# A change to a kernel

A Trainium2 kernel in raw Bass for eight cores. Each change is traced through the code before it is run; then its result is given, and at the end why.

## The inputs

From the reference program:

~~~python
kernel_name = 'mk_seq_postln_d1_jaxref_1024_518ee9'
def setup_inputs(seed: int = 0):
    np.random.seed(seed)
    _w = jnp.asarray
    def _L0_attn_setup():
        import jax, jax.numpy as jnp
        import numpy as np
        GAMMA = 0.9
        SCALE_BASE = 512.0
        def _xpos(x, downscale=False):
            B, L, D = x.shape
            half = D // 2
            scale_vec = (jnp.arange(0, D, 2, dtype=jnp.float32) + 0.4 * D) / (1.4 * D)
            power = jnp.arange(L, dtype=jnp.float32) / SCALE_BASE
            scale = scale_vec[None, :] ** power[:, None]
            if downscale:
                scale = 1.0 / scale
            inv_freq = 1.0 / 10000.0 ** (jnp.arange(half, dtype=jnp.float32) / half)
            sinusoid = jnp.arange(L, dtype=jnp.float32)[:, None] * inv_freq[None, :]
            sin = jnp.repeat(jnp.sin(sinusoid) * scale, 2, axis=-1)
            cos = jnp.repeat(jnp.cos(sinusoid) * scale, 2, axis=-1)
            x_even = x[..., 0::2]
            x_odd = x[..., 1::2]
            rot = jnp.stack((-x_odd, x_even), axis=-1).reshape(x.shape)
            return x * cos + rot * sin
        def _get_D(seq_len):
            n = jnp.arange(seq_len, dtype=jnp.float32)[:, None]
            m = jnp.arange(seq_len, dtype=jnp.float32)[None, :]
            D = GAMMA ** jnp.abs(n - m)
            return D
        key = jax.random.key(seed)
        k1, k2, k3, k4 = jax.random.split(key, 4)
        B, L, H, Dh = (8, 2048, 1024, 1024)
        X = jax.random.normal(k1, (B, L, H), dtype=jnp.float32)
        W_Q = jax.random.normal(k2, (H, Dh), dtype=jnp.float32) / H
        W_K = jax.random.normal(k3, (H, Dh), dtype=jnp.float32) / H
        W_V = jax.random.normal(k4, (H, Dh), dtype=jnp.float32) / H
        return {'X': X, 'W_Q': W_Q, 'W_K': W_K, 'W_V': W_V}
    _L0_attn_in = _L0_attn_setup()
    def _L0_ffn_setup():
        import jax, jax.numpy as jnp
        import numpy as np
        D_MODEL = 1024
        D_FF = 4096
        NUM_EXPERTS = 8
        TOP_K = 2
        BATCH = 4
        SEQ = 2048
        key = jax.random.key(seed)
        ks = jax.random.split(key, 8)
        s = 0.02
        x = jax.random.normal(ks[0], (BATCH, SEQ, D_MODEL), dtype=jnp.float32)
        router_w = jax.random.normal(ks[1], (D_MODEL, NUM_EXPERTS), dtype=jnp.float32) * s
        router_b = jnp.zeros((NUM_EXPERTS,), dtype=jnp.float32)
        W1 = jax.random.normal(ks[2], (NUM_EXPERTS, D_MODEL, D_FF), dtype=jnp.float32) * s
        b1 = jnp.zeros((NUM_EXPERTS, D_FF), dtype=jnp.float32)
        W2 = jax.random.normal(ks[3], (NUM_EXPERTS, D_FF, D_MODEL), dtype=jnp.float32) * s
        b2 = jnp.zeros((NUM_EXPERTS, D_MODEL), dtype=jnp.float32)
        return {'x': x, 'router_w': router_w, 'router_b': router_b, 'W1': W1, 'b1': b1, 'W2': W2, 'b2': b2}
    _L0_ffn_in = _L0_ffn_setup()
    _d = {
        "L0_attn_X": _L0_attn_in["X"],
        "L0_attn_W_Q": _L0_attn_in["W_Q"],
        "L0_attn_W_K": _L0_attn_in["W_K"],
        "L0_attn_W_V": _L0_attn_in["W_V"],
        "L0_ffn_router_w": _L0_ffn_in["router_w"],
        "L0_ffn_router_b": _L0_ffn_in["router_b"],
        "L0_ffn_W1": _L0_ffn_in["W1"],
        "L0_ffn_b1": _L0_ffn_in["b1"],
        "L0_ffn_W2": _L0_ffn_in["W2"],
        "L0_ffn_b2": _L0_ffn_in["b2"],
    }
    _x0 = _d["L0_attn_X"]
    _d["L0_attn_X"] = jax.random.normal(jax.random.fold_in(jax.random.key(seed), 1), (8, 4096, 1024), dtype=_x0.dtype)
    del _x0
    return _d
~~~

## The kernel

This version passes the check below. Parts that the changes do not touch are left out, as marked.

~~~python
import contextlib
import numpy as np
import ml_dtypes
import concourse.bass as bass
import concourse.mybir as mybir
from concourse.bass_utils import run_bass_kernel_spmd
F32 = mybir.dt.float32
BF16 = mybir.dt.bfloat16
I32 = mybir.dt.int32
U32 = mybir.dt.uint32
AF = mybir.ActivationFunctionType
ALU = mybir.AluOpType
AX = mybir.AxisListType.X
L = 4096
D = 1024
DC = 8
TC = 32
NQ = 32
DFF = 4096
FC = 32
NE = 8
BAND = 384
GW = 2 * BAND + 128
TT = 256
NTILE = 2 * L // TT + NE - 1
SEG = L
NSLOT = NE * SEG + TT
FAR = 1048576.0
K_IOTA, K_THR, K_TILE, K_BASE, K_COL, K_TOK, K_ONE = 0, 8, 23, 62, 70, 72, 104
K_ALL = 112
GAMMA = 0.9
EPS = 1e-5
def _constants():
# ... lines 34 to 58 left out
    perm = np.concatenate([np.arange(0, D, 2), np.arange(1, D, 2)])
    return cq, sq, ck, sk, g, small, consts, empty, perm
def win_chunks(t):
    return max(0, t - BAND // 128), min(TC, t + 1 + BAND // 128)
# ... lines 63 to 65 left out
    def up(self):
        self.n += 1
        return self.n
def build():
# ... lines 70 to 78 stand in the diff
    sk_d = nc.dram_tensor("sk", [512, L], F32, kind="ExternalInput").ap()
    g_d = nc.dram_tensor("gband", [128, GW], F32, kind="ExternalInput").ap()
    sm_d = nc.dram_tensor("small", [128, 384], BF16, kind="ExternalInput").ap()
    k_d = nc.dram_tensor("consts", [128, K_ALL], F32, kind="ExternalInput").ap()
    empty_d = nc.dram_tensor("empty", [NSLOT, 4], I32, kind="ExternalInput").ap()
    rw_d = nc.dram_tensor("rw", [D, NE], F32, kind="ExternalInput").ap()
    rbb_d = nc.dram_tensor("rbb", [128, NE], F32, kind="ExternalInput").ap()
    wf_d = [nc.dram_tensor(f"wf{j}", [NE * 128, 8192], F32, kind="ExternalInput").ap() for j in range(8)]
# ... lines 87 to 91 left out
    slot_d = nc.dram_tensor("slot_s", [NSLOT, 4], I32, kind="Internal").ap()
# ... lines 93 to 97 left out
        def sb(self, name, shape, dtype):
            self.off = (self.off + 31) & ~31
            t = nc.alloc_sbuf_tensor_at(name, shape, dtype, offset=self.off)
            self.off += int(np.prod(shape[1:])) * (2 if dtype == BF16 else 4)
            assert self.off <= SB_LIMIT, (name, self.off)
            return t
    P = Bump(SB_BASE)
    sm_s = P.sb("sm_s", [128, 384], BF16)
    id_s, below_s, every_s = sm_s[:, 0:128], sm_s[:, 128:256], sm_s[:, 256:384]
    k_s = P.sb("k_s", [128, K_ALL], F32)
    rbb_s = P.sb("rbb_s", [128, NE], F32)
# ... lines 109 to 111 left out
    s1_s = P.sb("s1_s", [128, 16], F32)
    zq_s = P.sb("zq_s", [128, 4], F32)
    mq_s = P.sb("mq_s", [128, 4], F32)
    dq_s = P.sb("dq_s", [128, 4], F32)
    eq_s = P.sb("eq_s", [128, 4], F32)
# ... lines 117 to 141 left out
    sl_s = [P.sb(f"sl{i}", [128, 8], I32) for i in range(5)]
    b1_s = [P.sb(f"b1{i}", [128, FC], F32) for i in range(2)]
    persist_end = P.off
    A = Bump(persist_end)
    kt_s = [A.sb(f"kt{c}", [128, L], BF16) for c in range(DC)]
# ... lines 147 to 172 stand in the diff
    assert Z.off == kv_end
    xg_s = [Z.sb(f"xg{i}", [128, 2 * D], BF16) for i in range(2)]
    ag_s = Z.sb("ag_s", [128, 2 * D], F32)
    h_s = Z.sb("h_s", [128, FC * TT], BF16)
    xT_s = [Z.sb(f"xT{i}", [128, DC * TT], BF16) for i in range(2)]
# ... lines 178 to 180 left out
    psA = nc.alloc_psum_tensor("psA", [128, 1024], F32)
    psA2 = nc.alloc_psum_tensor("psA2", [128, 1024], F32)
    psB = nc.alloc_psum_tensor("psB", [128, 1024], F32)
    psT = nc.alloc_psum_tensor("psT", [128, 1024], BF16)
    psC = nc.alloc_psum_tensor("psC", [128, 512], F32)
    stack = contextlib.ExitStack()
    sem = lambda name: stack.enter_context(nc.semaphore(name))
    with stack:
# ... lines 189 to 196 stand in the diff
        k_ps = sem("k_ps")
        v_ps = sem("v_ps")
        kf_cp = sem("kf_cp")
        v_cp = sem("v_cp")
        k_rot = sem("k_rot")
        dve = sem("dve")
        act = sem("act")
        xq_ld = [sem(f"xq_ld{i}") for i in range(2)]
# ... lines 205 to 212 stand in the diff
        exp_done = sem("exp_done")
        dq_done = sem("dq_done")
        eq_done = sem("eq_done")
        pb_done = sem("pb_done")
        pt_ps = sem("pt_ps")
        pt_cp = sem("pt_cp")
        pv_ps = sem("pv_ps")
        v1_add = sem("v1_add")
# ... lines 221 to 223 left out
        x2k_done = sem("x2k_done")
        x2_ps = sem("x2_ps")
        x2t_cp = sem("x2t_cp")
        x2k_wr = [sem(f"x2k_wr{i}") for i in range(2)]
        sum_wr = [sem(f"sum_wr{i}") for i in range(2)]
        empty_wr = sem("empty_wr")
        r_ps = sem("r_ps")
        lg_up = sem("lg_up")
# ... lines 232 to 236 left out
        base_up = sem("base_up")
# ... lines 238 to 245 left out
        w1_ld = [sem(f"w1_ld{g}") for g in range(4)]
        w2_ld = [sem(f"w2_ld{g}") for g in range(4)]
# ... lines 248 to 254 left out
        yv_done = sem("yv_done")
        out_done = sem("out_done")
# ... lines 257 to 273 stand in the diff
                    e.wait_ge(k_rot, 2 * (idx - 1))
# ... lines 275 to 326 stand in the diff
        def pool_scatter(e, u):
            sl = u % 2
            e.wait_ge(si_done, u + 1)
            e.wait_ge(pay_done, u + 1)
            if u == 0:
                e.wait_ge(empty_wr, 16)
            for k in range(2):
# ... lines 334 to 347 stand in the diff
                    e.dma_start(out=sum_d[u * 128:(u + 1) * 128, :], in_=x2k_t[u % 2][:]).then_inc(sum_wr[u % 2], 16)
                if t >= 3:
                    pool_scatter(e, t - 3)
                for g in range(3):
# ... lines 352 to 361 stand in the diff
        def pool_slots(e, i):
            if i >= 5:
# ... lines 364 to 406 left out
        def pool_sums_in(e, i):
# ... lines 408 to 410 left out
            for h in range(2):
                e.indirect_dma_start(ag_s[:, h * D:(h + 1) * D], None, sum_d,
# ... lines 413 to 422 stand in the diff
                e.wait_ge(x2k_wr[i], 16 * NQ // 2)
                e.wait_ge(sum_wr[i], 16 * NQ // 2)
# ... lines 425 to 428 left out
            pool_slots(e, 1)
            pool_slots(e, 2)
# ... lines 431 to 436 stand in the diff
                    pool_sums_out(e, i - 1)
                pool_sums_in(e, i)
# ... lines 439 to 457 left out
        @block.gpsimd
        def _(e):
# ... lines 460 to 522 stand in the diff
                    mm = e.matmul(psB[:, nb * 512:(nb + 1) * 512], pt_s[:, i * 128:(i + 1) * 128],
                                  v_s[lo + i][:, nb * 512:(nb + 1) * 512],
                                  start=(i == 0), stop=(i == hi - lo - 1))
            mm.then_inc(pv_ps, 1)
        def pe_scores(e, t, q):
            ps = psA if q % 2 == 0 else psA2
            if t == 0 and q < 2:
                e.wait_ge(kf_cp, 64)
                e.wait_ge(v_cp, 32)
                e.wait_ge(k_rot, 64)
            else:
# ... lines 534 to 549 stand in the diff
        def pe_rank(e, u):
            e.wait_ge(oh_done, u + 1)
            e.wait_ge(lg_up, u + 1)
            if u >= 1:
                e.wait_ge(base_up, u)
            e.matmul(psC[:, 8:16], below_s, ohb_s[u % 2][:], start=True, stop=True)
            e.matmul(psC[:, 16:24], every_s, ohb_s[u % 2][:], start=True, stop=True).then_inc(rank_ps, 1)
        def pe_router(e, u):
            e.wait_ge(x2t_cp, u + 1)
# ... lines 559 to 591 stand in the diff
            if 2 * i + h >= 1:
                e.wait_ge(xT_cp, 2 * i + h)
            for c in range(DC):
                tr = e.transpose(psT[:, c * 128:(c + 1) * 128],
                                 xg_s[i % 2][:, h * D + c * 128:h * D + (c + 1) * 128], id_s)
            tr.then_inc(xT_ps, 1)
        def pe_first(e, i, g):
            e.wait_ge(w1_ld[g], 16 * (i + 1))
            for k in range(4):
                n = 16 * i + 4 * g + k
                ps = psA if n % 4 < 2 else psA2
# ... lines 603 to 644 left out
        def _(e):
            pe_kv(e)
# ... lines 647 to 708 stand in the diff
            e.bn_stats(bst_s[:, 6:12], vbuf[:, 512:1024]).then_inc(dve, 1)
# ... lines 710 to 716 left out
            e.tensor_scalar(s1_s[:, 13:14], mv_s[:, 1:2], EPS, None, op0=ALU.add).then_inc(vep_done, 1)
            e.wait_ge(rstd_done, i + 1)
            e.scalar_tensor_tensor(s1_s[:, 12:13], mv_s[:, 0:1], -1.0, s1_s[:, 11:12],
                                   op0=ALU.mult, op1=ALU.mult).then_inc(nmr_done, 1)
        def dve_ln1(e, t):
            e.wait_ge(pv_ps, t + 1)
            e.wait_ge(xr_ld[t % 2], 16 * (t // 2 + 1))
            if t >= 1:
                e.wait_ge(x2k_done, t)
            e.tensor_add(v1_s[:], psB[:], xr_s[t % 2][:]).then_inc(v1_add, 1)
            e.wait_ge(v1_add, t + 1)
            dve_norm(e, v1_s[:], t)
# ... lines 729 to 738 stand in the diff
            e.tensor_tensor(b, mq_s[:, 2:3], mq_s[:, 3:4], ALU.min).then_inc(dve, 1)
# ... lines 740 to 747 stand in the diff
            e.reduce_sum(zz, t4, axis=AX).then_inc(dve, 1)
            e.wait_ge(dve, v.up())
            e.reciprocal(rz, zz).then_inc(dve, 1)
            e.wait_ge(dve, v.up())
            e.tensor_scalar(rq_s[:], eq_s[:], rz, None, op0=ALU.mult).then_inc(dve, 1)
            e.wait_ge(dve, v.up())
            lo, hi = win_chunks(t)
# ... lines 755 to 813 left out
        def dve_place(e, u):
            sl = u % 2
            e.wait_ge(rank_ps, u + 1)
            if u == 0:
                e.tensor_copy(base_s[:], k_s[:, K_BASE:K_BASE + 8]).then_inc(dve, 1)
                e.wait_ge(dve, v.up())
            else:
                e.wait_ge(base_up, u)
            e.tensor_add(pos_s[:], psC[:, 8:16], base_s[:]).then_inc(dve, 1)
            e.wait_ge(dve, v.up())
            e.tensor_add(base_s[:], psC[:, 16:24], base_s[:]).then_inc(base_up, 1)
            for k in range(2):
                e.tensor_mul(pr_s[:, 8 * k:8 * k + 8], oh_s[sl][:, 8 * k:8 * k + 8], pos_s[:]).then_inc(dve, 1)
                v.up()
            e.wait_ge(dve, v.n)
            e.reduce_sum(rk_s[:], pr_s[:].rearrange("p (k x) -> p k x", x=8), axis=AX).then_inc(dve, 1)
            e.wait_ge(dve, v.up())
            if u >= 2:
                e.wait_ge(slot_wr[sl], 32 * (u // 2))
            e.tensor_copy(si_s[sl][:], rk_s[:]).then_inc(si_done, 1)
        def dve_map(e):
# ... lines 835 to 876 left out
            e.tensor_scalar(row_s[:], ei_s[:], 128.0, k_s[:, K_COL:K_COL + 1], op0=ALU.mult, op1=ALU.add).then_inc(dve, 1)
# ... lines 878 to 882 left out
            e.tensor_scalar(st_s[:, 1:NTILE], st_s[:, 1:NTILE], FAR, None, op0=ALU.mult).then_inc(dve, 1)
# ... lines 884 to 908 stand in the diff
            if i >= 2:
                e.wait_ge(h_ps, 16 * (i - 1))
            e.tensor_copy(xT_s[i % 2][:].rearrange("p (c n) -> p c n", n=TT)[:, :, h * 128:(h + 1) * 128],
                          psT[:].rearrange("p (c n) -> p c n", n=128)).then_inc(xT_cp, 1)
# ... lines 913 to 919 left out
        def dve_finish(e, i, j):
            nb, h = j // 2, j % 2
# ... lines 922 to 953 left out
            dve_experts(e)
# ... lines 955 to 966 stand in the diff
            e.wait_ge(act, a_.up())
            if i >= 1:
                e.wait_ge(nmr_done, i)
            e.activation(s1_s[:, 11:12], s1_s[:, 10:11], AF.Exp, scale=-0.5).then_inc(rstd_done, 1)
            e.wait_ge(rstd_done, i + 1)
            e.wait_ge(nmr_done, i + 1)
            e.activation(dst, vbuf, AF.Identity, bias=s1_s[:, 12:13], scale=s1_s[:, 11:12]).then_inc(done, 1)
        def act_exp(e, t, q):
            ps = psA if q % 2 == 0 else psA2
            e.wait_ge(m_done, 4 * t + q + 1)
            if t >= 1 and q == 0:
                e.wait_ge(pb_done, t)
            e.activation(exp_s[:, q * 1024:(q + 1) * 1024], ps[:], AF.Exp, bias=mq_s[:, q:q + 1],
                         accum_out=zq_s[:, q:q + 1]).then_inc(exp_done, 1)
# ... lines 981 to 1028 stand in the diff
            act_norm(e, yv_s[:, h * D:(h + 1) * D], on_s[:, h * D:(h + 1) * D], out_done, NQ + 2 * i + h)
        def act_experts(e):
            for i in range(NTILE):
# ... lines 1032 to 1034 left out
                for fc in range(FC):
                    n, b = 16 * i + fc // 2, fc % 2
                    ps = psA if n % 4 < 2 else psA2
# ... lines 1038 to 1051 left out
def kernel(L0_attn_X, L0_attn_W_Q, L0_attn_W_K, L0_attn_W_V,
           L0_ffn_router_w, L0_ffn_router_b, L0_ffn_W1, L0_ffn_b1,
# ... lines 1054 to 1062 stand in the diff
    w2 = np.asarray(L0_ffn_W2, f32).reshape(NE, 2, 16, 128, 2, 512).transpose(4, 1, 0, 3, 2, 5).reshape(
        4, NE, 128, 16, 512)
    wf = [np.ascontiguousarray(w[j]).reshape(NE * 128, 8192) for w in (w1, w2) for j in range(4)]
    b1 = np.ascontiguousarray(
        np.asarray(L0_ffn_b1, f32).reshape(NE, FC, 128).transpose(0, 2, 1)).reshape(NE * 128, FC)
# ... lines 1068 to 1083 left out
~~~

## The check

Each version is built for the chip and then run in the instruction-level simulator with its race detector on. The run must end, and the outputs must be finite and agree with the reference within bounds. A version can fail by a data race, a semaphore race, a deadlock, NaN or inf, wrong values, a read of memory that it has not written, or a refusal by the build. The simulator fills memory that was never written with NaN and refuses most reads of bytes that still belong to an earlier tile.

## Change 1, to the kernel above

~~~diff
--- before.py
+++ after.py
@@ -70,9 +70,9 @@
     nc = bass.Bass("TRN2", target_bir_lowering=False)
     xt = nc.dram_tensor("xt", [D, L], F32, kind="ExternalInput").ap()
     xtok = nc.dram_tensor("xtok", [L, D], F32, kind="ExternalInput").ap()
-    wq_d = nc.dram_tensor("wq", [D, D], F32, kind="ExternalInput").ap()
-    wk_d = nc.dram_tensor("wk", [D, D], F32, kind="ExternalInput").ap()
-    wv_d = nc.dram_tensor("wv", [D, D], F32, kind="ExternalInput").ap()
+    wq_d = nc.dram_tensor("wq", [128, DC * D], F32, kind="ExternalInput").ap()
+    wk_d = nc.dram_tensor("wk", [4 * 128, 2048], F32, kind="ExternalInput").ap()
+    wv_d = nc.dram_tensor("wv", [2 * 128, 4096], F32, kind="ExternalInput").ap()
     cq_d = nc.dram_tensor("cq", [512, L], F32, kind="ExternalInput").ap()
     sq_d = nc.dram_tensor("sq", [512, L], F32, kind="ExternalInput").ap()
     ck_d = nc.dram_tensor("ck", [512, L], F32, kind="ExternalInput").ap()
@@ -147,26 +147,30 @@
     v_s = [A.sb(f"v{c}", [128, D], BF16) for c in range(TC)]
     kv_end = A.off
     Z = Bump(kv_end)
-    w0_s = Z.sb("w0_s", [128, 2 * DC * D], BF16)
+    wk_s = [Z.sb(f"wk{i}", [128, 2048], BF16) for i in range(4)]
+    wv_s = [Z.sb(f"wv{i}", [128, 4096], BF16) for i in range(2)]
     xsl_s = [Z.sb(f"xsl{i}", [128, DC * 512], BF16) for i in range(2)]
-    kf_s = Z.sb("kf_s", [128, 2048], F32)
+    kr_s = Z.sb("kr_s", [128, 1024], F32)
+    kf_s = [Z.sb("kf0", [128, 1024], F32)]
     cs_s = [Z.sb(f"cs{i}", [128, 1024], F32) for i in range(2)]
+    kf_s.append(Z.sb("kf1", [128, 1024], F32))
     Z = Bump(kv_end)
     wqb_s = Z.sb("wqb_s", [128, DC * D], BF16)
-    xq_s = [Z.sb(f"xq{i}", [128, D], BF16) for i in range(2)]
-    cqs_s = [Z.sb(f"cqs{i}", [128, 512], F32) for i in range(2)]
-    sqs_s = [Z.sb(f"sqs{i}", [128, 512], F32) for i in range(2)]
-    xr_s = [Z.sb(f"xr{i}", [128, D], F32) for i in range(2)]
     exp_s = Z.sb("exp_s", [128, L], BF16)
-    pb_s = Z.sb("pb_s", [128, GW], BF16)
-    qt_s = Z.sb("qt_s", [128, D], BF16)
-    pt_s = Z.sb("pt_s", [128, 7 * 128], BF16)
     v1_s = Z.sb("v1_s", [128, D], F32)
     x2k_t = [Z.sb(f"x2k_t{i}", [128, D], BF16) for i in range(2)]
+    xq_s = [Z.sb(f"xq{i}", [128, D], BF16) for i in range(2)]
+    cqs_s = [Z.sb("cqs0", [128, 512], F32)]
+    sqs_s = [Z.sb("sqs0", [128, 512], F32)]
+    cqs_s.append(Z.sb("cqs1", [128, 512], F32))
+    sqs_s.append(Z.sb("sqs1", [128, 512], F32))
     x2t_t = [Z.sb(f"x2t_t{i}", [128, D], BF16) for i in range(2)]
-    qf_s = Z.sb("qf_s", [128, D], F32)
-    rsc_s = Z.sb("rsc_s", [128, 512], F32)
+    qt_s = [Z.sb(f"qt{i}", [128, D], BF16) for i in range(2)]
+    rsc_s = Z.sb("rsc_s", [128, 1024], F32)
+    pb_s = Z.sb("pb_s", [128, GW], BF16)
+    pt_s = Z.sb("pt_s", [128, 7 * 128], BF16)
     g_s = Z.sb("g_s", [128, GW], F32)
+    xr_s = [Z.sb(f"xr{i}", [128, D], F32) for i in range(2)]
     Z = Bump(persist_end)
     w2_s = [Z.sb(f"w2g{g}", [128, 8192], BF16) for g in range(4)]
     w1_s = [Z.sb(f"w1g{g}", [128, 8192], BF16) for g in range(4)]
@@ -189,8 +193,8 @@
         pre_ld = sem("pre_ld")
         g_ld = sem("g_ld")
         rw_ld = sem("rw_ld")
-        wk_ld = sem("wk_ld")
-        wv_ld = sem("wv_ld")
+        wk_ld = [sem(f"wk_ld{i}") for i in range(4)]
+        wv_ld = [sem(f"wv_ld{i}") for i in range(2)]
         wq_ld = sem("wq_ld")
         xsl_ld = [sem(f"xsl_ld{i}") for i in range(2)]
         cs_ld = [sem(f"cs_ld{i}") for i in range(2)]
@@ -205,8 +209,7 @@
         cqs_ld = [sem(f"cqs_ld{i}") for i in range(2)]
         xr_ld = [sem(f"xr_ld{i}") for i in range(2)]
         q_ps = sem("q_ps")
-        qf_a = sem("qf_a")
-        qf_v = sem("qf_v")
+        q_free = sem("q_free")
         q_rot = sem("q_rot")
         s_ps = sem("s_ps")
         m_done = sem("m_done")
@@ -257,17 +260,12 @@
         sum_up = sem("sum_up")
         out_wr = sem("out_wr")
         block = stack.enter_context(nc.Block())
-        def wait_kv_end(e):
-            e.wait_ge(k_ps, 64)
-            e.wait_ge(v_ps, 32)
-            e.wait_ge(kf_cp, 64)
-            e.wait_ge(v_cp, 32)
-            e.wait_ge(k_rot, 64)
+        def kv_order(tb):
+            idx = range(4 * tb, 4 * tb + 4)
+            if tb in (0, 7):
+                return [("k", i) for i in idx] + [("v", i) for i in idx]
+            return [(kind, i) for i in idx for kind in ("k", "v")]
         def sp_kv(e):
-            e.dma_start(out=sm_s[:], in_=sm_d).then_inc(pre_ld, 16)
-            e.dma_start(out=k_s[:], in_=k_d).then_inc(pre_ld, 16)
-            e.dma_start(out=rbb_s[:], in_=rbb_d).then_inc(pre_ld, 16)
-            e.dma_start(out=slot_d, in_=empty_d).then_inc(empty_wr, 16)
             for idx in range(32):
                 tb, pr, sl = idx // 4, idx % 4, idx % 2
                 if idx >= 2:
@@ -275,52 +273,71 @@
                 row, col = slice(pr * 128, (pr + 1) * 128), slice(tb * 512, (tb + 1) * 512)
                 e.dma_start(out=cs_s[sl][:, 0:512], in_=ck_d[row, col]).then_inc(cs_ld[sl], 16)
                 e.dma_start(out=cs_s[sl][:, 512:1024], in_=sk_d[row, col]).then_inc(cs_ld[sl], 16)
-        def sp_tile_loads(e, t):
+                if idx == 8:
+                    e.dma_start(out=sm_s[:], in_=sm_d).then_inc(pre_ld, 16)
+                    e.dma_start(out=k_s[:], in_=k_d).then_inc(pre_ld, 16)
+                    e.dma_start(out=rbb_s[:], in_=rbb_d).then_inc(pre_ld, 16)
+                    e.dma_start(out=slot_d, in_=empty_d).then_inc(empty_wr, 16)
+        def sp_turns(e, t):
             sl = t % 2
             tok = slice(t * 128, (t + 1) * 128)
             if t >= 2:
-                e.wait_ge(q_rot, 8 * (t - 1))
+                e.wait_ge(q_rot, 2 * (t - 1))
             e.dma_start(out=cqs_s[sl][:].rearrange("p (c n) -> p c n", n=128),
                         in_=cq_d.rearrange("(c p) n -> p c n", p=128)[:, :, tok]).then_inc(cqs_ld[sl], 16)
             e.dma_start(out=sqs_s[sl][:].rearrange("p (c n) -> p c n", n=128),
                         in_=sq_d.rearrange("(c p) n -> p c n", p=128)[:, :, tok]).then_inc(cqs_ld[sl], 16)
+        def sp_rows(e, t):
             if t >= 2:
                 e.wait_ge(v1_add, t - 1)
-            e.dma_start(out=xr_s[sl][:], in_=xtok[tok, :]).then_inc(xr_ld[sl], 16)
+            e.dma_start(out=xr_s[t % 2][:], in_=xtok[t * 128:(t + 1) * 128, :]).then_inc(xr_ld[t % 2], 16)
         def sp_attention(e):
-            wait_kv_end(e)
+            e.wait_ge(v_ps, 28)
+            e.wait_ge(k_ps, 56)
+            sp_turns(e, 0)
+            e.wait_ge(k_rot, 64)
             e.dma_start(out=g_s[:], in_=g_d).then_inc(g_ld, 16)
-            sp_tile_loads(e, 0)
-            sp_tile_loads(e, 1)
+            sp_rows(e, 0)
+            sp_rows(e, 1)
+            e.wait_ge(v_ps, 32)
+            e.wait_ge(k_ps, 64)
+            sp_turns(e, 1)
             for t in range(NQ + 1):
+                if t + 2 < NQ:
+                    sp_turns(e, t + 2)
                 if t >= 1:
                     tok = slice((t - 1) * 128, t * 128)
                     e.wait_ge(x2k_done, t)
                     e.dma_start(out=x2k_d[tok, :], in_=x2k_t[(t - 1) % 2][:]).then_inc(x2k_wr[(t - 1) % 2], 16)
-                if 2 <= t + 1 < NQ:
-                    sp_tile_loads(e, t + 1)
+                    if t + 1 < NQ:
+                        sp_rows(e, t + 1)
         @block.sync
         def _(e):
             sp_kv(e)
             sp_attention(e)
             e.wait_ge(out_wr, 32 * NTILE)
+        def pool_slab(e, tb):
+            if tb >= 2:
+                e.wait_ge(v_ps, 4 * (tb - 1))
+                e.wait_ge(k_ps, 8 * (tb - 1))
+            e.dma_start(out=xsl_s[tb % 2][:].rearrange("p (c n) -> p c n", n=512),
+                        in_=xt.rearrange("(c p) n -> p c n", p=128)[:, :, tb * 512:(tb + 1) * 512]
+                        ).then_inc(xsl_ld[tb % 2], 16)
         def pool_kv(e):
+            pool_slab(e, 0)
+            for i in range(4):
+                e.dma_start(out=wk_s[i][:], in_=wk_d[i * 128:(i + 1) * 128, :]).then_inc(wk_ld[i], 16)
+            for i in range(2):
+                e.dma_start(out=wv_s[i][:], in_=wv_d[i * 128:(i + 1) * 128, :]).then_inc(wv_ld[i], 16)
+            pool_slab(e, 1)
             e.dma_start(out=rwb_s[:].rearrange("p (c e) -> p c e", e=NE),
                         in_=rw_d.rearrange("(c p) e -> p c e", p=128)).then_inc(rw_ld, 16)
-            e.dma_start(out=w0_s[:, 0:DC * D].rearrange("p (c n) -> p c n", n=D),
-                        in_=wk_d.rearrange("(c p) n -> p c n", p=128)).then_inc(wk_ld, 16)
-            e.dma_start(out=w0_s[:, DC * D:2 * DC * D].rearrange("p (c n) -> p c n", n=D),
-                        in_=wv_d.rearrange("(c p) n -> p c n", p=128)).then_inc(wv_ld, 16)
-            for tb in range(8):
-                if tb >= 2:
-                    e.wait_ge(v_ps, 4 * (tb - 1))
-                e.dma_start(out=xsl_s[tb % 2][:].rearrange("p (c n) -> p c n", n=512),
-                            in_=xt.rearrange("(c p) n -> p c n", p=128)[:, :, tb * 512:(tb + 1) * 512]
-                            ).then_inc(xsl_ld[tb % 2], 16)
+            for tb in range(2, 8):
+                pool_slab(e, tb)
         bound = {}
         def pool_tile_load(e, t):
             if t >= 2:
-                e.wait_ge(q_ps, 8 * (t - 1))
+                e.wait_ge(q_ps, t - 1)
             e.dma_start(out=xq_s[t % 2][:].rearrange("p (c n) -> p c n", n=128),
                         in_=xt.rearrange("(c p) n -> p c n", p=128)[:, :, t * 128:(t + 1) * 128]
                         ).then_inc(xq_ld[t % 2], 16)
@@ -334,14 +351,15 @@
                 e.indirect_dma_start(slot_d, bass.IndirectOffsetOnAxis(si_s[sl][:, k:k + 1], 0),
                                      pay_s[sl][:, 4 * k:4 * k + 4], None).then_inc(slot_wr[sl], 16)
         def pool_attention(e):
-            wait_kv_end(e)
-            e.dma_start(out=wqb_s[:].rearrange("p (c n) -> p c n", n=D),
-                        in_=wq_d.rearrange("(c p) n -> p c n", p=128)).then_inc(wq_ld, 16)
+            e.wait_ge(v_ps, 28)
+            e.wait_ge(k_ps, 56)
             pool_tile_load(e, 0)
             pool_tile_load(e, 1)
+            e.wait_ge(k_ps, 64)
+            e.dma_start(out=wqb_s[:], in_=wq_d).then_inc(wq_ld, 16)
             for t in range(NQ + 3):
-                if 2 <= t + 1 < NQ:
-                    pool_tile_load(e, t + 1)
+                if t + 2 < NQ:
+                    pool_tile_load(e, t + 2)
                 if 1 <= t <= NQ:
                     u = t - 1
                     e.wait_ge(x2k_done, u + 1)
@@ -352,10 +370,13 @@
                     if t == 8 * g + 12:
                         e.wait_ge(pv_ps, 8 * g + 11)
                         e.dma_start(out=w1_s[g][:], in_=wf_d[g][0:128, :]).then_inc(w1_ld[g], 16)
-                if t == NQ:
+                if t == NQ - 1:
                     e.wait_ge(s_ps, 4 * NQ)
                     e.dma_start(out=w2_s[0][:], in_=wf_d[4][0:128, :]).then_inc(w2_ld[0], 16)
-            e.wait_ge(q_ps, 8 * NQ)
+                if t == NQ:
+                    e.wait_ge(pv_ps, NQ)
+                    e.dma_start(out=w1_s[3][:], in_=wf_d[3][0:128, :]).then_inc(w1_ld[3], 16)
+            e.wait_ge(q_ps, NQ)
             e.memset(xg_s[0][:], 0.0)
             e.memset(xg_s[1][:], 0.0)
             e.memset(ag_s[:], 0.0).then_inc(zero_done, 1)
@@ -413,10 +434,6 @@
                                      bass.IndirectOffsetOnAxis(sl_s[i % 5][:, 4 * h:4 * h + 1], 0),
                                      bounds_check=bound["token"], oob_is_err=False).then_inc(ag_ld, 16)
         def pool_experts(e):
-            e.wait_ge(pv_ps, NQ)
-            e.dma_start(out=w1_s[3][:], in_=wf_d[3][0:128, :]).then_inc(w1_ld[3], 16)
-            for g in range(1, 4):
-                e.dma_start(out=w2_s[g][:], in_=wf_d[4 + g][0:128, :]).then_inc(w2_ld[g], 16)
             e.wait_ge(map_done, 1)
             for i in range(2):
                 e.wait_ge(slot_wr[i], 32 * NQ // 2)
@@ -431,6 +448,8 @@
             pool_tokens(e, 0)
             pool_biases(e, 0)
             pool_tokens(e, 1)
+            for g in range(1, 4):
+                e.dma_start(out=w2_s[g][:], in_=wf_d[4 + g][0:128, :]).then_inc(w2_ld[g], 16)
             for i in range(NTILE):
                 more = i + 1 < NTILE
                 if i >= 1:
@@ -460,63 +479,72 @@
             pool_kv(e)
             pool_attention(e)
             pool_experts(e)
+        def pe_key(e, idx):
+            tb, pr = idx // 4, idx % 4
+            x = xsl_s[tb % 2]
+            if tb == 0:
+                e.wait_ge(wk_ld[pr], 16)
+            for half in range(2):
+                if idx >= 1:
+                    e.wait_ge(kf_cp, 2 * (idx - 1) + half + 1)
+                for di in range(DC):
+                    mm = e.matmul(psA[:, half * 512:(half + 1) * 512],
+                                  wk_s[pr][:, di * 256 + half * 128: di * 256 + half * 128 + 128],
+                                  x[:, di * 512:(di + 1) * 512],
+                                  start=(di == 0), stop=(di == DC - 1))
+                mm.then_inc(k_ps, 1)
+        def pe_value(e, idx):
+            tb, pr = idx // 4, idx % 4
+            x = xsl_s[tb % 2]
+            ps = psA2 if idx % 2 == 0 else psB
+            if idx >= 2:
+                e.wait_ge(v_cp, idx - 1)
+            for nb in range(2):
+                if idx == 0:
+                    e.wait_ge(wv_ld[nb], 16)
+                for di in range(DC):
+                    mm = e.matmul(ps[:, nb * 512:(nb + 1) * 512],
+                                  x[:, di * 512 + pr * 128: di * 512 + pr * 128 + 128],
+                                  wv_s[nb][:, di * 512:(di + 1) * 512],
+                                  start=(di == 0), stop=(di == DC - 1))
+            mm.then_inc(v_ps, 1)
         def pe_kv(e):
-            for idx in range(32):
-                tb, pr = idx // 4, idx % 4
-                x = xsl_s[tb % 2]
+            for tb in range(8):
                 e.wait_ge(xsl_ld[tb % 2], 16 * (tb // 2 + 1))
-                if idx == 0:
-                    e.wait_ge(wk_ld, 16)
-                for half, do in ((0, pr), (1, pr + 4)):
-                    if idx >= 1:
-                        e.wait_ge(kf_cp, 2 * (idx - 1) + half + 1)
-                    for di in range(DC):
-                        mm = e.matmul(psA[:, half * 512:(half + 1) * 512],
-                                      w0_s[:, di * D + do * 128: di * D + do * 128 + 128],
-                                      x[:, di * 512:(di + 1) * 512],
-                                      start=(di == 0), stop=(di == DC - 1))
-                    mm.then_inc(k_ps, 1)
-                ps = psA2 if idx % 2 == 0 else psB
-                if idx == 0:
-                    e.wait_ge(wv_ld, 16)
-                if idx >= 2:
-                    e.wait_ge(v_cp, idx - 1)
-                for di in range(DC):
-                    for nb in range(2):
-                        mm = e.matmul(ps[:, nb * 512:(nb + 1) * 512],
-                                      x[:, di * 512 + pr * 128: di * 512 + pr * 128 + 128],
-                                      w0_s[:, DC * D + di * D + nb * 512: DC * D + di * D + (nb + 1) * 512],
-                                      start=(di == 0), stop=(di == DC - 1))
-                mm.then_inc(v_ps, 1)
+                for kind, idx in kv_order(tb):
+                    if kind == "k":
+                        pe_key(e, idx)
+                    else:
+                        pe_value(e, idx)
         def pe_q(e, t):
             e.wait_ge(xq_ld[t % 2], 16 * (t // 2 + 1))
             if t == 0:
                 e.wait_ge(wq_ld, 16)
                 e.wait_ge(v_cp, 32)
-            if t >= 2:
-                e.wait_ge(v1_add, t - 1)
+            if t in (1, 2):
+                e.wait_ge(q_free, t)
+            if t >= 3:
+                e.wait_ge(v1_add, t - 2)
             for do in range(DC):
                 for di in range(DC):
                     mm = e.matmul(psB[:, do * 128:(do + 1) * 128],
                                   wqb_s[:, di * D + do * 128: di * D + do * 128 + 128],
                                   xq_s[t % 2][:, di * 128:(di + 1) * 128],
                                   start=(di == 0), stop=(di == DC - 1))
-                mm.then_inc(q_ps, 1)
+            mm.then_inc(q_ps, 1)
         def pe_probs_transpose(e, t):
             lo, hi = win_chunks(t)
             e.wait_ge(pb_done, t + 1)
             if t == 0:
                 e.wait_ge(pre_ld, 48)
-            if t >= 1:
-                e.wait_ge(x2t_cp, t)
+            if t >= 2:
+                e.wait_ge(x2t_cp, t - 1 if t < NQ - 1 else NQ - 1)
             for i in range(hi - lo):
                 tr = e.transpose(psT[:, i * 128:(i + 1) * 128], pb_s[:, i * 128:(i + 1) * 128], id_s)
             tr.then_inc(pt_ps, 1)
         def pe_pv(e, t):
             lo, hi = win_chunks(t)
-            if t + 1 < NQ:
-                e.wait_ge(qf_a, 4 * (t + 2))
-                e.wait_ge(qf_v, 4 * (t + 2))
+            e.wait_ge(q_free, min(t + 3, NQ))
             e.wait_ge(pt_cp, t + 1)
             for i in range(hi - lo):
                 for nb in range(2):
@@ -534,16 +562,16 @@
                 e.wait_ge(exp_done, 4 * t + q - 1)
             for kb in range(2):
                 for di in range(DC):
-                    if q == 0 and kb == 0:
-                        e.wait_ge(q_rot, 8 * t + 2 * (di % 4) + di // 4 + 1)
+                    if q == 0 and kb == 0 and di % 4 == 0:
+                        e.wait_ge(q_rot, 2 * t + di // 4 + 1)
                     mm = e.matmul(ps[:, kb * 512:(kb + 1) * 512],
-                                  qt_s[:, di * 128:(di + 1) * 128],
+                                  qt_s[t % 2][:, di * 128:(di + 1) * 128],
                                   kt_s[di][:, q * 1024 + kb * 512: q * 1024 + (kb + 1) * 512],
                                   start=(di == 0), stop=(di == DC - 1))
             mm.then_inc(s_ps, 1)
         def pe_x2_transpose(e, t):
             e.wait_ge(x2k_done, t + 1)
-            e.wait_ge(pt_cp, t + 1)
+            e.wait_ge(pt_cp, min(t + 2, NQ) if t != NQ - 2 else NQ - 1)
             for c in range(DC):
                 tr = e.transpose(psT[:, c * 128:(c + 1) * 128], x2k_t[t % 2][:, c * 128:(c + 1) * 128], id_s)
             tr.then_inc(x2_ps, 1)
@@ -559,33 +587,39 @@
             if u == 0:
                 e.wait_ge(rw_ld, 16)
             if u >= 1:
-                e.wait_ge(lg_up, u)
-            if u >= 2:
-                e.wait_ge(base_up, u - 1)
+                e.wait_ge(base_up, u)
             for di in range(DC):
                 mm = e.matmul(psC[:, 0:NE], x2t_t[u % 2][:, di * 128:(di + 1) * 128],
                               rwb_s[:, di * NE:(di + 1) * NE], start=(di == 0), stop=(di == DC - 1))
             mm.then_inc(r_ps, 1)
         def pe_attention(e):
-            for t in range(NQ + 2):
-                if t < NQ:
-                    pe_q(e, t)
-                if 1 <= t <= NQ:
+            pe_q(e, 0)
+            for t in range(NQ):
+                pe_scores(e, t, 0)
+                if t + 1 < NQ:
+                    pe_q(e, t + 1)
+                pe_scores(e, t, 1)
+                if t >= 1:
                     pe_probs_transpose(e, t - 1)
+                if t >= 3:
+                    pe_rank(e, t - 3)
+                pe_scores(e, t, 2)
+                if t >= 1:
                     pe_pv(e, t - 1)
-                if t < NQ:
-                    pe_scores(e, t, 0)
-                    pe_scores(e, t, 1)
-                if 1 <= t <= NQ:
-                    pe_x2_transpose(e, t - 1)
-                if t < NQ:
-                    pe_scores(e, t, 2)
                 if t >= 2:
-                    pe_rank(e, t - 2)
-                if 1 <= t <= NQ:
-                    pe_router(e, t - 1)
-                if t < NQ:
-                    pe_scores(e, t, 3)
+                    pe_x2_transpose(e, t - 2)
+                pe_scores(e, t, 3)
+                if t >= 2:
+                    pe_router(e, t - 2)
+            pe_rank(e, NQ - 3)
+            pe_x2_transpose(e, NQ - 2)
+            pe_router(e, NQ - 2)
+            pe_probs_transpose(e, NQ - 1)
+            pe_pv(e, NQ - 1)
+            pe_rank(e, NQ - 2)
+            pe_x2_transpose(e, NQ - 1)
+            pe_router(e, NQ - 1)
+            pe_rank(e, NQ - 1)
         def pe_tokens(e, i, h):
             e.wait_ge(xg_ld[i % 2], 32 * (i // 2 + 1))
             e.wait_ge(x2t_cp, NQ)
@@ -647,62 +681,65 @@
             pe_attention(e)
             pe_experts(e)
         v = Steps()
+        def dve_value(e, idx):
+            ps = psA2 if idx % 2 == 0 else psB
+            e.wait_ge(v_ps, idx + 1)
+            e.tensor_copy(v_s[idx][:], ps[:]).then_inc(v_cp, 1)
+        def dve_key(e, idx):
+            tb, pr, sl = idx // 4, idx % 4, idx % 2
+            ke, ko = kf_s[sl][:, 0:512], kf_s[sl][:, 512:1024]
+            t1, t2 = kr_s[:, 0:512], kr_s[:, 512:1024]
+            col = slice(tb * 512, (tb + 1) * 512)
+            Ct, St = cs_s[sl][:, 0:512], cs_s[sl][:, 512:1024]
+            e.wait_ge(kf_cp, 2 * idx + 2)
+            e.wait_ge(cs_ld[sl], 32 * (idx // 2 + 1))
+            if idx >= 1:
+                e.wait_ge(k_rot, 2 * idx)
+            e.tensor_mul(t1, ke, Ct).then_inc(dve, 1)
+            v.up()
+            e.tensor_mul(t2, ko, St).then_inc(dve, 1)
+            e.wait_ge(dve, v.up())
+            e.tensor_sub(kt_s[pr][:, col], t1, t2).then_inc(k_rot, 1)
+            e.wait_ge(k_rot, 2 * idx + 1)
+            e.tensor_mul(t1, ko, Ct).then_inc(dve, 1)
+            v.up()
+            e.tensor_mul(t2, ke, St).then_inc(dve, 1)
+            e.wait_ge(dve, v.up())
+            e.tensor_add(kt_s[pr + 4][:, col], t1, t2).then_inc(k_rot, 1)
         def dve_kv(e):
-            ke, ko = kf_s[:, 0:512], kf_s[:, 512:1024]
-            t1, t2 = kf_s[:, 1024:1536], kf_s[:, 1536:2048]
-            for idx in range(32):
-                tb, pr, sl = idx // 4, idx % 4, idx % 2
-                ps = psA2 if idx % 2 == 0 else psB
-                col = slice(tb * 512, (tb + 1) * 512)
-                Ct, St = cs_s[sl][:, 0:512], cs_s[sl][:, 512:1024]
-                e.wait_ge(v_ps, idx + 1)
-                e.tensor_copy(v_s[idx][:], ps[:]).then_inc(v_cp, 1)
-                e.wait_ge(kf_cp, 2 * idx + 2)
-                e.wait_ge(cs_ld[sl], 32 * (idx // 2 + 1))
-                if idx >= 1:
-                    e.wait_ge(k_rot, 2 * idx)
-                e.tensor_mul(t1, ke, Ct).then_inc(dve, 1)
-                v.up()
-                e.tensor_mul(t2, ko, St).then_inc(dve, 1)
-                e.wait_ge(dve, v.up())
-                e.tensor_sub(kt_s[pr][:, col], t1, t2).then_inc(k_rot, 1)
-                e.wait_ge(k_rot, 2 * idx + 1)
-                e.tensor_mul(t1, ko, Ct).then_inc(dve, 1)
-                v.up()
-                e.tensor_mul(t2, ke, St).then_inc(dve, 1)
-                e.wait_ge(dve, v.up())
-                e.tensor_add(kt_s[pr + 4][:, col], t1, t2).then_inc(k_rot, 1)
+            for tb in range(8):
+                order = kv_order(tb)
+                if tb not in (0, 7):
+                    order = [order[i ^ 1] for i in range(8)]
+                for kind, idx in order:
+                    if kind == "k":
+                        dve_key(e, idx)
+                    else:
+                        dve_value(e, idx)
         def dve_q(e, t):
-            e.wait_ge(q_ps, 8 * t + 8)
+            sl = t % 2
+            qe, qo = psB[:, 0:512], psB[:, 512:1024]
+            t1, t2 = rsc_s[:, 0:512], rsc_s[:, 512:1024]
+            Ct, St = cqs_s[sl][:], sqs_s[sl][:]
+            e.wait_ge(q_ps, t + 1)
+            e.wait_ge(cqs_ld[sl], 32 * (t // 2 + 1))
+            e.wait_ge(k_rot, 64)
             if t >= 1:
-                e.wait_ge(q_rot, 8 * t)
-            for do in range(4, 8):
-                e.tensor_copy(qf_s[:, do * 128:(do + 1) * 128], psB[:, do * 128:(do + 1) * 128]).then_inc(qf_v, 1)
-            sl = t % 2
-            t1, t2 = rsc_s[:, 0:128], rsc_s[:, 128:256]
-            t3, t4 = rsc_s[:, 256:384], rsc_s[:, 384:512]
-            e.wait_ge(cqs_ld[sl], 32 * (t // 2 + 1))
-            if t >= 1:
-                e.wait_ge(s_ps, 4 * t)
-            for pr in range(4):
-                qe = qf_s[:, pr * 128:(pr + 1) * 128]
-                qo = qf_s[:, (pr + 4) * 128:(pr + 5) * 128]
-                Ct = cqs_s[sl][:, pr * 128:(pr + 1) * 128]
-                St = sqs_s[sl][:, pr * 128:(pr + 1) * 128]
-                e.wait_ge(qf_a, 4 * t + pr + 1)
-                e.wait_ge(qf_v, 4 * t + pr + 1)
-                if 8 * t + 2 * pr >= 1:
-                    e.wait_ge(q_rot, 8 * t + 2 * pr)
-                e.tensor_mul(t1, qe, Ct).then_inc(dve, 1)
-                v.up()
-                e.tensor_mul(t2, qo, St).then_inc(dve, 1)
-                e.wait_ge(dve, v.up())
-                e.tensor_sub(qt_s[:, pr * 128:(pr + 1) * 128], t1, t2).then_inc(q_rot, 1)
-                e.tensor_mul(t3, qo, Ct).then_inc(dve, 1)
-                v.up()
-                e.tensor_mul(t4, qe, St).then_inc(dve, 1)
-                e.wait_ge(dve, v.up())
-                e.tensor_add(qt_s[:, (pr + 4) * 128:(pr + 5) * 128], t3, t4).then_inc(q_rot, 1)
+                e.wait_ge(q_rot, 2 * t)
+            if t >= 2:
+                e.wait_ge(s_ps, 4 * (t - 1))
+            e.tensor_mul(t1, qe, Ct).then_inc(dve, 1)
+            v.up()
+            e.tensor_mul(t2, qo, St).then_inc(dve, 1)
+            e.wait_ge(dve, v.up())
+            e.tensor_sub(qt_s[sl][:, 0:512], t1, t2).then_inc(q_rot, 1)
+            e.wait_ge(q_rot, 2 * t + 1)
+            e.tensor_mul(t1, qo, Ct).then_inc(dve, 1)
+            v.up()
+            e.tensor_mul(t2, qe, St).then_inc(q_free, 1)
+            e.wait_ge(dve, v.n)
+            e.wait_ge(q_free, t + 1)
+            e.tensor_add(qt_s[sl][:, 512:1024], t1, t2).then_inc(q_rot, 1)
         def dve_norm(e, vbuf, i):
             e.bn_stats(bst_s[:, 0:6], vbuf[:, 0:512]).then_inc(dve, 1)
             v.up()
@@ -729,10 +766,11 @@
         def dve_max(e, t, q):
             ps = psA if q % 2 == 0 else psA2
             e.wait_ge(s_ps, 4 * t + q + 1)
+            if t >= 1 and q == 0:
+                e.wait_ge(eq_done, t)
             e.reduce_max(mq_s[:, q:q + 1], ps[:], axis=AX, negate=True).then_inc(m_done, 1)
-        def dve_softmax_tail(e, t):
+        def dve_least(e, t):
             a, b, mn = s1_s[:, 0:1], s1_s[:, 1:2], s1_s[:, 2:3]
-            t4, zz, rz = s1_s[:, 4:8], s1_s[:, 8:9], s1_s[:, 9:10]
             e.wait_ge(m_done, 4 * t + 4)
             e.tensor_tensor(a, mq_s[:, 0:1], mq_s[:, 1:2], ALU.min).then_inc(dve, 1)
             v.up()
@@ -740,8 +778,9 @@
             e.wait_ge(dve, v.up())
             e.tensor_tensor(mn, a, b, ALU.min).then_inc(dve, 1)
             e.wait_ge(dve, v.up())
-            for q in range(4):
-                e.tensor_sub(dq_s[:, q:q + 1], mn, mq_s[:, q:q + 1]).then_inc(dq_done, 1)
+            e.tensor_scalar(dq_s[:], mq_s[:], -1.0, mn, op0=ALU.mult, op1=ALU.add).then_inc(dq_done, 1)
+        def dve_probs(e, t):
+            t4, zz, rz = s1_s[:, 4:8], s1_s[:, 8:9], s1_s[:, 9:10]
             e.wait_ge(eq_done, t + 1)
             e.tensor_mul(t4, zq_s[:], eq_s[:]).then_inc(dve, 1)
             e.wait_ge(dve, v.up())
@@ -884,25 +923,33 @@
             e.wait_ge(dve, v.up())
             e.tensor_add(wix_s[:, 1:NTILE], st_s[:, 1:NTILE], row_s[:, 1:NTILE]).then_inc(map_done, 1)
         def dve_attention(e):
-            wait_kv_end(e)
-            for t in range(NQ + 3):
-                if t < NQ:
-                    dve_q(e, t)
-                    if t >= 1:
-                        dve_ln1(e, t - 1)
-                    dve_max(e, t, 0)
-                if 2 <= t < NQ + 2:
-                    dve_choose(e, t - 2)
-                if t < NQ:
-                    dve_max(e, t, 1)
+            dve_q(e, 0)
+            for t in range(NQ):
+                if t >= 1:
+                    dve_least(e, t - 1)
+                if t >= 3:
+                    dve_choose(e, t - 3)
+                if t >= 1:
+                    dve_probs(e, t - 1)
+                dve_max(e, t, 0)
+                if t + 1 < NQ:
+                    dve_q(e, t + 1)
+                dve_max(e, t, 1)
                 if t >= 3:
                     dve_place(e, t - 3)
-                if t < NQ:
-                    dve_max(e, t, 2)
-                    dve_max(e, t, 3)
-                    dve_softmax_tail(e, t)
-                if t == NQ:
+                dve_max(e, t, 2)
+                if t >= 1:
                     dve_ln1(e, t - 1)
+                dve_max(e, t, 3)
+            dve_least(e, NQ - 1)
+            dve_choose(e, NQ - 3)
+            dve_probs(e, NQ - 1)
+            dve_place(e, NQ - 3)
+            dve_choose(e, NQ - 2)
+            dve_ln1(e, NQ - 1)
+            dve_place(e, NQ - 2)
+            dve_choose(e, NQ - 1)
+            dve_place(e, NQ - 1)
             dve_map(e)
         def dve_tokens(e, i, h):
             e.wait_ge(xT_ps, 2 * i + h + 1)
@@ -955,12 +1002,12 @@
         a_ = Steps()
         def act_kv(e):
             for idx in range(32):
-                if idx >= 1:
-                    e.wait_ge(k_rot, 2 * idx)
+                if idx >= 2:
+                    e.wait_ge(k_rot, 2 * (idx - 1))
                 for half in range(2):
                     e.wait_ge(k_ps, 2 * idx + half + 1)
                     cols = slice(half * 512, (half + 1) * 512)
-                    e.copy(kf_s[:, cols], psA[:, cols]).then_inc(kf_cp, 1)
+                    e.copy(kf_s[idx % 2][:, cols], psA[:, cols]).then_inc(kf_cp, 1)
         def act_norm(e, vbuf, dst, done, i):
             e.wait_ge(vep_done, i + 1)
             e.activation(s1_s[:, 10:11], s1_s[:, 13:14], AF.Ln).then_inc(act, 1)
@@ -981,48 +1028,53 @@
         def act_choose(e, u):
             e.wait_ge(nd_done, u + 1)
             e.activation(ga_s[:, 1:2], ga_s[:, 0:1], AF.Exp).then_inc(e2_done, 1)
+        def act_rest(e, t):
+            e.wait_ge(dq_done, t + 1)
+            e.wait_ge(exp_done, 4 * t + 4)
+            e.activation(eq_s[:], dq_s[:], AF.Exp).then_inc(eq_done, 1)
+        def act_probs_copy(e, u):
+            lo, hi = win_chunks(u)
+            e.wait_ge(pt_ps, u + 1)
+            if u >= 1:
+                e.wait_ge(pv_ps, u)
+            e.copy(pt_s[:, 0:(hi - lo) * 128], psT[:, 0:(hi - lo) * 128]).then_inc(pt_cp, 1)
+        def act_x2t_copy(e, u):
+            e.wait_ge(x2_ps, u + 1)
+            if u >= 2:
+                e.wait_ge(r_ps, u - 1)
+            e.copy(x2t_t[u % 2][:], psT[:]).then_inc(x2t_cp, 1)
+        def act_ln1(e, u):
+            e.wait_ge(v1_add, u + 1)
+            if u >= 2:
+                e.wait_ge(x2k_wr[u % 2], 16 * (u // 2))
+                e.wait_ge(sum_wr[u % 2], 16 * (u // 2))
+                e.wait_ge(x2_ps, u - 1)
+            act_norm(e, v1_s[:], x2k_t[u % 2][:], x2k_done, u)
         def act_attention(e):
-            for t in range(NQ + 2):
-                if t < NQ:
-                    if t >= 1:
-                        e.wait_ge(q_rot, 8 * t)
-                    e.wait_ge(q_ps, 8 * t + 4)
-                    for do in range(4):
-                        e.copy(qf_s[:, do * 128:(do + 1) * 128], psB[:, do * 128:(do + 1) * 128]).then_inc(qf_a, 1)
-                if 1 <= t <= NQ:
-                    u = t - 1
-                    lo, hi = win_chunks(u)
-                    e.wait_ge(pt_ps, u + 1)
-                    if u >= 1:
-                        e.wait_ge(pv_ps, u)
-                    e.copy(pt_s[:, 0:(hi - lo) * 128], psT[:, 0:(hi - lo) * 128]).then_inc(pt_cp, 1)
-                    if t == NQ:
-                        act_choose(e, t - 2)
-                    e.wait_ge(v1_add, u + 1)
-                    if u >= 2:
-                        e.wait_ge(x2k_wr[u % 2], 16 * (u // 2))
-                        e.wait_ge(sum_wr[u % 2], 16 * (u // 2))
-                        e.wait_ge(x2_ps, u - 1)
-                    act_norm(e, v1_s[:], x2k_t[u % 2][:], x2k_done, u)
-                if t < NQ:
-                    act_exp(e, t, 0)
-                    if t >= 2:
-                        act_choose(e, t - 2)
-                    act_exp(e, t, 1)
-                if 1 <= t <= NQ:
-                    u = t - 1
-                    e.wait_ge(x2_ps, u + 1)
-                    if u >= 2:
-                        e.wait_ge(r_ps, u - 1)
-                    e.copy(x2t_t[u % 2][:], psT[:]).then_inc(x2t_cp, 1)
-                if t < NQ:
-                    act_exp(e, t, 2)
-                    act_exp(e, t, 3)
-                    e.wait_ge(dq_done, 4 * t + 4)
-                    e.wait_ge(exp_done, 4 * t + 4)
-                    e.activation(eq_s[:], dq_s[:], AF.Exp).then_inc(eq_done, 1)
-                if t == NQ + 1:
-                    act_choose(e, t - 2)
+            for t in range(NQ):
+                if t >= 1:
+                    act_exp(e, t - 1, 3)
+                    act_rest(e, t - 1)
+                if t >= 3:
+                    act_choose(e, t - 3)
+                act_exp(e, t, 0)
+                if t >= 1:
+                    act_probs_copy(e, t - 1)
+                act_exp(e, t, 1)
+                act_exp(e, t, 2)
+                if t >= 2:
+                    act_x2t_copy(e, t - 2)
+                if t >= 1:
+                    act_ln1(e, t - 1)
+            act_exp(e, NQ - 1, 3)
+            act_rest(e, NQ - 1)
+            act_choose(e, NQ - 3)
+            act_x2t_copy(e, NQ - 2)
+            act_probs_copy(e, NQ - 1)
+            act_choose(e, NQ - 2)
+            act_ln1(e, NQ - 1)
+            act_x2t_copy(e, NQ - 1)
+            act_choose(e, NQ - 1)
         def act_tile_norm(e, i, h):
             if h == 0 and i >= 1:
                 e.wait_ge(out_wr, 32 * i)
@@ -1054,9 +1106,12 @@
            L0_ffn_W2, L0_ffn_b2):
     cq, sq, ck, sk, g, small, consts, empty, perm = _constants()
     f32 = np.float32
-    wq_p = np.ascontiguousarray(np.asarray(L0_attn_W_Q, f32)[:, perm])
-    wk_p = np.ascontiguousarray(np.asarray(L0_attn_W_K, f32)[:, perm])
-    wv = np.ascontiguousarray(np.asarray(L0_attn_W_V, f32))
+    wq_p = np.ascontiguousarray(
+        np.asarray(L0_attn_W_Q, f32)[:, perm].reshape(DC, 128, D).transpose(1, 0, 2)).reshape(128, DC * D)
+    wk_p = np.ascontiguousarray(
+        np.asarray(L0_attn_W_K, f32)[:, perm].reshape(DC, 128, 2, 4, 128).transpose(3, 1, 0, 2, 4)).reshape(512, 2048)
+    wv = np.ascontiguousarray(
+        np.asarray(L0_attn_W_V, f32).reshape(DC, 128, 2, 512).transpose(2, 1, 0, 3)).reshape(256, 4096)
     rbb = np.ascontiguousarray(np.broadcast_to(
         np.asarray(L0_ffn_router_b, f32)[None, :], (128, NE)))
     w1 = np.asarray(L0_ffn_W1, f32).reshape(NE, DC, 128, 4, 1024).transpose(3, 0, 2, 1, 4)
~~~

### Trace

1. Hunks in order.
 - `wq/wk/wv` are repacked on the host and redeclared.
 - The SBUF maps after `kv_end` are reordered: `kf_s` and `qt_s` become lists, the lists `wk_s` and `wv_s` and the tensor `kr_s` are new, and `qf_s` and `w0_s` go.
 - `wk_ld`/`wv_ld` become lists; `q_free` replaces `qf_a`/`qf_v`.
 - `wait_kv_end` goes and `kv_order` arrives.
 - SP and Pool load with split phase waits; `q_rot` and `q_ps` change scale; the expert weight loads move.
 - PE: key/value functions, psB, psT and psC waits, and the loop order.
 - DVE: key/value order, `dve_q` reading psB directly, `dve_least`/`dve_probs`, and the loop order.
 - ACT: two `kf_s` slots and a new loop order.
 - Host packing.

2. Host packing. `wk_p` reshapes to (c,p,half,pr,n) and transposes to (pr,p,c,half,n), so row block pr, column `di*256 + half*128` is permuted column block half*4+pr, the old `do`. `wv` becomes (nb,p,c,n), read as `wv_s[nb][:, di*512...]`. `wq` becomes (p,c,n). All match, and the casting DMAs stay on Pool, where the Trainium skill puts casts.

3. Space, in bytes per partition from `kv_end`.
 - KV: wk 0–16384, wv –32768, xsl0 –40960, xsl1 –49152, kr –53248, kf0 –57344, cs –65536, kf1 –69632.
 - Attention: wqb –16384, exp –24576, v1 –28672, x2k –32768, xq –36864, cqs0/sqs0 –40960, cqs1/sqs1 –45056, x2t –49152, qt –53248, rsc –57344, pb –59136, pt –60928, g –64512, xr –72704.
 - The old attention map also summed to 72704, so the peak is unchanged.

4. Does an early load land on live KV data?
 - xq, cqs0 and sqs0 lie in xsl0, last read in tb 6. They wait `v_ps, 28` and `k_ps, 56`, the counts at the end of tb 6.
 - cqs1/sqs1 lie in xsl1 and wait 32 and 64. wqb lies on wk and waits `k_ps, 64`.
 - g and xr lie on cs and kf1 and wait `k_rot, 64`; the last add follows every rotation read.
 - rsc and qt: `dve_q` waits `k_rot, 64`. exp, v1 and x2k lie on wv; their writers follow scores that PE issues after `v_cp, 32`.
 - Every overlay has its wait.

5. KV order. In tb 0 PE and DVE both do k0..3 then v0..3. In tb 1 PE does k4,v4,... and DVE v4,k4,.... PE k4 needs `kf_cp` 7 and 8; ACT copy 3 needs `k_rot` 4, which DVE k1 gives. v4 waits `v_cp` 3. tb 7 is keys first on both sides. ACT copy idx waits `k_rot` 2(idx-1), so key idx-2 has left that slot. No cycle.

6. psB in `dve_q`. Each multiply has one PSUM and one SBUF input, which VectorE allows. `q_free` is raised by the last multiply, `t2 = qe*St`; the earlier `t1 = qo*Ct` also reads psB and only raises `dve`. Can PE overwrite its bank early? The skill's PSUM page gives VectorE as a strict FIFO, and its VectorE page says the next op starts only after the pipe empties; so the earlier read is over. The add waits both `dve` and `q_free`.

7. psB order on PE: q0, q1, q2, pv0, q3, pv1, ..., q31, pv29, pv30, pv31.
 - q1 and q2 wait `q_free` 1 and 2. q3 waits `v1_add` 1, the read of pv0. pv0 waits `q_free` 3, the read of q2.
 - Does pv30, directly after pv29, lack a `v1_add` wait? It waits `pt_cp` 31. ACT's probs copy 30 follows `act_ln1(29)`, which waited `v1_add` 30. Likewise pv31: probs copy 31 follows `act_ln1(30)`, which waited 31. Both close.

8. psT order: loop t does probs t-1, then x2 t-2.
 - probs(t') waits `x2t_cp` t'-1, the copy of x2(t'-2); x2(t') waits `pt_cp` t'+2.
 - Tail: x2(29), then x2(30) with only `pt_cp` 31. But `pe_router(29)` in between waits `x2t_cp` 30 on PE itself. probs(31) waits 31; x2(31) waits `pt_cp` 32.
 - The special cases are counted right.

9. psC order is router u, rank u, router u+1. Router waits `base_up` u (place u-1 has read ranks); rank waits `lg_up` u+1. Tail: router(30) waits place(29), which DVE reaches after probs(31) without needing router(30). Ordered.

10. Softmax state.
 - `mq_s` is rewritten by max(t,0) after `eq_done` t; `act_rest` itself waited `exp_done` 4t, so all four bias reads are over.
 - `zq_s` and `exp_s` are rewritten after `pb_done` t, which also covers `eq_s`. `dq_s` is rewritten after DVE saw `eq_done`.
 - dq = -mq + mn equals the old mn - mq; one increment is matched by `dq_done, t + 1`.

11. Deadlock in a middle trip, t=10.
 - DVE least(9), choose(7), probs(9) need ACT exp(9,3), rest(9), choose(7), in that ACT order; router(7) ran in PE loop 9.
 - ACT exp(10,0) needs `pb_done` 10. PE scores(10,1), probs transpose 9, rank(7) precede DVE place(7), then max(10,2).
 - PE pv(9) needs `q_free` 12, from q(11), which DVE runs after max(10,0). x2(8) needs ln1(8) of ACT loop 9.
 - ACT x2t copy 8, then ln1(9), answers DVE ln1(9); max(10,3) feeds the next trip. It moves.

12. Tail. PE: rank29, x2 30, router30, probs31, pv31, rank30, x2 31, router31, rank31. DVE: least31, choose29, probs31, place29, choose30, ln1 31, place30, choose31, place31. ACT: exp, rest, choose29, x2t30, probs copy31, choose30, ln1 31, x2t31, choose31. Each need has its producer earlier. Lines inside `dve_choose` are left out and unchanged.

13. Loads. `sp_turns(t)` waits `q_rot` 2(t-1) and `pool_tile_load(t)` waits `q_ps` t-1: both mean q(t-2) finished. qt[t%2] waits `s_ps` 4(t-1), scores through t-2. `sp_rows(t)` waits `v1_add` t-1. Pool at t=31 blocks on `s_ps` 128; those scores need scatter 26 and x2k writes already issued. w2 groups 1–3 over kt2..7 come after that wait, w1[3] after `pv_ps` 32.

14. Constants move to SP idx 8; their printed users follow PE's `pre_ld, 48` or wait `empty_wr`. Expert overlays: xg/ag wait `q_ps, NQ`; h over x2k follows Pool's `x2k_wr` and `sum_wr` waits. `pe_tokens` waits `x2t_cp, NQ`, after ACT's last ln1, so psB and psT are free.

15. Weighing: no fault stands. The riskiest new access is PE overwriting psB after DVE's direct read, with pv30 and pv31 lacking a direct wait; `q_free` and `pt_cp` behind `act_ln1` close it. What remains is the left-out code. The forecast is a pass.

Verdict before the run: it passes the check (chance of passing: 85 in 100).

### Result

The version passed the check. It also gave the right result on a Trainium2 chip.

## Why change 1 passed

A near version deadlocked:

~~~text
DeadlockException: Deadlock detected!
simulate(): machine quiescent with 5 timeline(s) still parked — deadlock:
  Core 0: PE waits for DVE, DVE waits for PE.
  Core 0: PE is stuck at I-3932 (EventSemaphore, just before kernel.py:530): v1_add (Sem139) is 0 and must be >= 1. DVE I-28358 (TensorTensor, kernel.py:763) would add 1, but comes 21 instructions after I-28337, where DVE is stuck; 31 more instructions would add to it.
  Core 0: DVE is stuck at I-28337 (EventSemaphore, just after kernel.py:771): q_ps (Sem127) is 2 and must be >= 3. PE I-3996 (Matmult, kernel.py:530) would add 1, but comes 64 instructions after I-3932, where PE is stuck; 29 more instructions would add to it.
[cut]
~~~

From that version to this one:

~~~diff
--- before.py
+++ after.py
@@ -522,8 +522,8 @@
                 e.wait_ge(wq_ld, 16)
                 e.wait_ge(v_cp, 32)
-            if t == 1:
-                e.wait_ge(q_free, 1)
-            if t >= 2:
-                e.wait_ge(v1_add, t - 1)
+            if t in (1, 2):
+                e.wait_ge(q_free, t)
+            if t >= 3:
+                e.wait_ge(v1_add, t - 2)
             for do in range(DC):
                 for di in range(DC):
~~~

It could most easily have broken at query projection 2. In `pe_attention` that projection, `pe_q(e, t + 1)` at t = 1, is issued before `pe_pv(e, t - 1)`, the product for tile 0. On DVE, `dve_q(e, t + 1)` likewise precedes `dve_ln1(e, t - 1)`.

The near version used `if t >= 2: e.wait_ge(v1_add, t - 1)`, so projection 2 waited for `v1_add` 1. DVE's ln1(0) gives that count, but comes after `dve_q(2)`, which waits for `q_ps` 3; only projection 2 raises that. The message shows this cycle: PE stuck at I-3932 with `v1_add` 0, DVE stuck at I-28337 with `q_ps` 2.

The passing version has `if t in (1, 2): e.wait_ge(q_free, t)`, and `v1_add, t - 2` from t = 3. Projection 2 then needs only `dve_q(1)` to have read psB, since no product has used psB yet. Projection 3 needs ln1(0), which DVE runs one trip earlier. The product for tile 0 still waits `q_free` 3.

The rule comes from the code and the message: a wait must cover, directly or through other waits, the last user already issued of the psB banks to be overwritten, because an in-order queue cannot pass a wait whose producer depends on a later instruction.

The trace in hindsight. Step 7 decided it: it put projections 0, 1 and 2 before the first product and gave the right counts. It tested them for overwriting only. Step 11 looked for a cycle at t = 10 and did not run t = 1, where the near version hung.

Step 6 is false in "the next op starts only after the pipe empties". The VectorE page adds that a next op that is not held starts earlier. FIFO order still puts the `qo*Ct` read before the increment of `q_free`.

Step 4's "Every overlay has its wait" left x2t, pb and pt unexamined. Steps 12 and 14 leaned partly on left-out lines. The run settles the race and deadlock doubts in the simulator; the chip result was right.

To carry over. When a change issues a projection ahead of an older product in a shared PSUM buffer, recount for the first trips which user came last, and check that the wait's producer stands before the dependent instruction on both queues.
